# A change to a kernel

A Trainium2 kernel in raw Bass. Each change is traced through the code before it is run; then its result is given, and at the end why.

## The inputs

The reference program's inputs, by name, type and shape:

~~~text
L0_attn_x: float32 [2, 1024, 512]
L0_attn_w_qkv: float32 [512, 768]
L0_attn_w_o: float32 [512, 512]
L0_ffn_W_up: float32 [512, 512]
L0_ffn_gate_w: float32 [4, 512]
L0_ffn_expert_bias: float32 [4]
L0_ffn_lora_A: float32 [4, 8, 512]
L0_ffn_lora_B: float32 [4, 512, 8]
L1_attn_Wq: float32 [512, 512]
L1_attn_Wk: float32 [128, 512]
L1_attn_Wv: float32 [128, 512]
L1_attn_Wo: float32 [512, 512]
L1_ffn_gate_q: int32 [1792, 512]
L1_ffn_gate_absmax: float32 [14336]
L1_ffn_up_q: int32 [1792, 512]
L1_ffn_up_absmax: float32 [14336]
L1_ffn_down_q: int32 [512, 1792]
L1_ffn_down_absmax: float32 [14336]
~~~

## The kernel

This version passes the check below. Parts that the changes do not touch are left out, as marked.

~~~python
from contextlib import ExitStack
import concourse.bass as bass
from concourse import mybir
F32 = mybir.dt.float32
BF16 = mybir.dt.bfloat16
I32 = mybir.dt.int32
ALU = mybir.AluOpType
ACT = mybir.ActivationFunctionType
AX = mybir.AxisListType
P = 128
T = 2048
D = 512
KC = D // P
NT = T // P
SEQ = 1024
NB = SEQ // P
H, KV, HD = 32, 8, 16
HALF = HD // 2
QK = (H + KV) * HD
QKV = QK + KV * HD
RB = QK // P
NE, NR = 4, 8
M = 1792
# ... lines 24 to 26 left out
WAVES = 32
NEG = -1.0e30
TAKEN = -3.0e38
NTILE = 2 * NB
SCOL = [P * j * (j + 1) // 2 for j in range(NB + 1)]
# ... lines 32 to 34 left out
CREDIT = 64
# ... lines 36 to 49 left out
CHUNKS = max_chunks()
# ... lines 51 to 60 left out
GROUP_BUFFERS = 4
# ... lines 62 to 64 left out
FAR = 1000.0
def kernel_program(nc, poly, x, wqkv0, wo0, wup, gate_lora, expert_bias, lora_b, wqkv1, wo1,
                   gate_q, gate_am, up_q, up_am, down_q, down_am,
                   rope_cos, rope_sin, ident, causal, quantile, kappa, out):
    qkT = [nc.dram_tensor(f"qkT_{l}", [3, 2, QK, SEQ], BF16, kind="Internal").ap() for l in (0, 1)]
# ... lines 70 to 75 left out
    ctx = ExitStack()
    with ctx:
        sems = {}
        def sem(name):
            if name not in sems:
                sems[name] = ctx.enter_context(nc.semaphore(name))
            return sems[name]
        def sb(c, name, shape, dt=F32):
            return c.enter_context(nc.sbuf_tensor(name, shape, dt))
        resid = sb(ctx, "resid", [P, NT, D])
        identf = sb(ctx, "identf", [P, P])
# ... lines 87 to 92 stand in the diff
        def credit_dma(eng, *names):
            for n in names:
                eng.sem_inc(sem(n), ONE_DMA)
        def credit(eng, l, *names):
            for n in names:
                eng.sem_inc(sem(f"{n}_{l}"), CREDIT)
# ... lines 99 to 113 left out
        def project_buffers(c, l):
            b = {}
            for k in range(2):
# ... lines 117 to 123 left out
                b["rs", k] = sb(c, f"rs{l}{k}", [P, 1])
                b["r", k] = sb(c, f"r{l}{k}", [P, QK])
                b["parts", k] = sb(c, f"parts{l}{k}", [P, 3, RB, P], BF16)
                b["v", k] = sb(c, f"v{l}{k}", [P, KV * HD])
                b["zm", k] = sb(c, f"zm{l}{k}", [P, NE * NR])
                b["zT", k] = sb(c, f"zT{l}{k}", [NE * NR, P])
            for n in range(4):
                b["t", n] = sb(c, f"rope_t{l}{n}", [P, H + KV, HALF])
            b["d1"] = sb(c, f"d1{l}", [P, RB, P])
            b["wqkv"] = sb(c, f"wqkv{l}", [P, KC, QKV])
# ... lines 134 to 139 stand in the diff
                b["lb"] = sb(c, "lb", [NE * NR, D])
                b["bias"] = sb(c, "bias", [P, NE])
                b["rank"] = sb(c, "rank", [P, NE])
# ... lines 143 to 147 left out
        QKV_PS = banks[:, 0:2, :].rearrange("p a n -> p (a n)")
        UP_PS = banks[:, 2, :]
        TX_PS = banks[:, 3, :].rearrange("p (c n) -> p c n", c=KC)
# ... lines 151 to 156 stand in the diff
            return (i - k) * 8 * N_STORES[l]
        def project_sync(eng, l, b, wqkv):
            def s(n):
# ... lines 160 to 172 left out
            for dst, src in loads:
                eng.dma_start(dst, src).then_inc(s("weights_in"), 16)
            def body(i, pos, seq, k, last):
                eng.wait_ge(sem(f"parts_ready_{l}"), CREDIT + i + 1)
                stand_alone(eng)
                for part in range(3):
                    dst = qkT[l][part, seq].rearrange("(c p) t -> p c t", p=P)
                    eng.dma_start(dst[:, :, bass.ts(pos, P)], b["parts", k][:, part]).then_inc(s(f"stored{k}"), 16)
# ... lines 181 to 185 left out
                eng.dma_start(v_d[l][seq][bass.ts(pos, P), :], b["v", k][:, :]).then_inc(s(f"stored{k}"), 16)
                if l == 1:
                    eng.dma_start(xT_d[:, :, bass.ts(i, P)], b["xT", k][:, :, :]).then_inc(s(f"stored{k}"), 16)
                elif not (isinstance(i, int)):
                    eng.wait_ge(sem("x_used_0"), CREDIT + i + 1)
                    stand_alone(eng)
                    eng.dma_start(b["xin", k][:, :], x[bass.ts(i + 2, P), :]).then_inc(s(f"x_in{k}"), 16)
# ... lines 193 to 195 left out
        def project_tensor(pe, l, b):
            def transpose_x(i, k):
                pe.wait_ge(sem(f"xn_ready_{l}"), CREDIT + i + 1)
# ... lines 199 to 205 stand in the diff
                pe.wait_ge(sem(f"xT_ready_{l}"), CREDIT + i + 1)
                pe.wait_ge(sem(f"qkv_free_{l}"), CREDIT + i)
                for lo, hi in ((0, 512), (512, QKV)):
                    for c in range(KC):
                        mm = nc.tensor.matmul(QKV_PS[:, lo:hi], b["xT", k][:, c, :], b["wqkv"][:, c, lo:hi],
                                              start=(c == 0), stop=(c == KC - 1))
                mm.then_inc(sem(f"qkv_done_{l}"), 1)
                if l == 0:
# ... lines 214 to 217 left out
                    for c in range(KC):
                        mm = nc.tensor.matmul(GL_PS, b["xT", k][:, c, :], b["gl"][:, c, :],
                                              start=(c == 0), stop=(c == KC - 1))
                    mm.then_inc(sem("gl_done_0"), 1)
                if not last:
# ... lines 223 to 231 stand in the diff
                    pe.wait_ge(sem("zT_ready_0"), CREDIT + i + 1)
                    nc.tensor.matmul(UP_PS, b["zT", k][:, :], b["lb"][:, :], start=False,
                                     stop=True).then_inc(sem("up_done_0"), 1)
            over_tiles(pe, body)
        def project_scalar(act, l, b):
            def head(i, k):
                act.wait_ge(sem(f"var_ready_{l}"), CREDIT + i + 1)
                nc.scalar.activation(b["sd", k][:, :], b["mv", k][:, 1:2], ACT.Sqrt,
                                     bias=b["eps"][:, :]).then_inc(sem(f"sd_ready_{l}"), 1)
# ... lines 241 to 247 stand in the diff
            def body(i, pos, seq, k, last):
                if not last:
                    head(i + 1, 1 - k)
                    act.wait_ge(sem(f"qkv_done_{l}" if l else "gl_done_0"), CREDIT + i)
                    if l:
                        act.wait_ge(sem(f"stored{1 - k}_1"), ONE_DMA + slot_stores(l, i + 1, 1 - k))
                    copy_x(i + 1, 1 - k)
# ... lines 255 to 260 stand in the diff
            over_tiles(act, body)
        def project_vector(v, l, b):
            dve = nc.vector
            credit(v, l, "var_ready", "xn_ready", "qkv_free", "r_ready", "zm_ready", "tr_free",
# ... lines 265 to 267 left out
                for e in range(NE):
                    dve.memset(b["rank"][:, e:e + 1], float(NE - e))
            v.drain().then_inc(sem(f"consts_ready_{l}"), 1)
# ... lines 271 to 276 stand in the diff
                    src = b["xin", k][:, :]
                    v.wait_ge(sem(f"x_in{k}_0"), (i - k) * 8 + 16)
                else:
# ... lines 280 to 285 left out
                dve.reciprocal(b["rs", k][:, :], b["sd", k][:, :])
                v.drain()
                v.wait_ge(sem(f"x_transposed_{l}"), CREDIT + i - 1)
                dve.tensor_scalar(b["xn", k][:, :], src, b["mv", k][:, 0:1], b["rs", k][:, :],
                                  ALU.subtract, ALU.mult).then_inc(sem(f"xn_ready_{l}"), 1)
            norm(0, 0)
            def body(i, pos, seq, k, last):
# ... lines 293 to 312 left out
                if l == 0:
# ... lines 314 to 327 left out
                    dve.tensor_tensor(b["zm", k][:, :].rearrange("p (e r) -> p e r", e=NE),
                                      GL_PS[:, NE:].rearrange("p (e r) -> p e r", e=NE),
                                      b["oh"][:, :].rearrange("p (e a) -> p e a", a=1).to_broadcast([P, NE, NR]),
                                      ALU.mult).then_inc(sem("zm_ready_0"), 1)
# ... lines 332 to 334 left out
                dve.tensor_copy(b["parts", k][:, 1], b["d1"][:, :, :])
                v.drain()
                dve.tensor_tensor(b["parts", k][:, 2], b["d1"][:, :, :], b["parts", k][:, 1], ALU.subtract)
# ... lines 338 to 370 left out
        def dequantise_gate_up(pool, b):
            nc.gpsimd.memset(b["token"][:, :], 0.0)
            pool.drain()
            def load(m, c, u):
                q_d, am_d = ((gate_q, gate_am), (up_q, up_am))[m]
                k, cols = u % 2, slice(u * DQ, (u + 1) * DQ)
                pool.dma_start(b["q", k][:, :], q_d[bass.ts(c, P), cols]).then_inc(sem(f"dq_moved{k}"), 16)
                for h in range(2):
                    pool.dma_start(b["am", k][64 * h:64 * h + 64, :],
                                   am_d[bass.ds(c * 2 + h, 1), cols].to_broadcast([64, DQ])).then_inc(sem(f"dq_moved{k}"), 16)
            def tile(m, c, u, following):
# ... lines 382 to 386 left out
                dequantise(pool, nc.gpsimd, b["q", k][:, :], b["am", k][:, :], b["res", k][:, :],
                           b["sign"][:, :], b["mag"][:, :], b["acc"][:, :])
                pool.dma_start(w_d[m][bass.ds(c, 1), :, cols].rearrange("a p n -> (a p) n"),
                               b["res", k][:, :]).then_inc(sem(f"dq_moved{k}"), 16)
            load(0, 0, 0)
            for m in range(2):
                with pool.Fori(0, KC - 1) as c:
                    for u in range(4):
                        tile(m, c, u, (m, c, u + 1) if u < 3 else (m, c + 1, 0))
                for u in range(4):
# ... lines 397 to 403 stand in the diff
        SIGNS = 3 * NTEST + NB - 1
        OPENING = 2 * NTILE
        TILES = NTEST + NTILE
        WINDOW_AT = [4 + 9 * q // NTEST for q in range(NTEST)]
        STORES_AT = {NSTEP - 3: range(0, 4), NSTEP - 2: range(4, 10), NSTEP - 1: range(10, NTILE)}
# ... lines 409 to 412 left out
        def pair_buffers(c):
# ... lines 414 to 418 left out
            for k in range(2):
                b["V", k] = sb(c, f"V{k}", [P, NB, 32])
                b["NM", k] = sb(c, f"NM{k}", [P, 2, SEQ], BF16)
                b["O", k] = sb(c, f"O{k}", [P, NB, 2 * HD])
                b["OT", k] = sb(c, f"OT{k}", [P, P])
                b["rs", k] = sb(c, f"rs{k}", [P, 2, 2])
                b["parts", k] = sb(c, f"mparts{k}", [P, 4, 2, 3], BF16)
                b["rest", k] = sb(c, f"rest{k}", [P, 2, 4])
                b["turned", k] = sb(c, f"turned{k}", [6, 4 * P], BF16)
                b["S", k] = sb(c, f"S{k}", [P, 2, SCOL[NB]])
                for n in STATE:
                    b[n, k] = sb(c, f"{n}{k}", [P, 2, NB])
# ... lines 431 to 444 stand in the diff
            b["Y"] = sb(c, "Y", [P, SEQ])
            b["ones"] = sb(c, "ones", [P, P], BF16)
            b["far_below"] = sb(c, "far_below", [P, P], BF16)
# ... lines 448 to 450 left out
            b["after"] = sb(c, "after", [P, 2, NB, 8])
            b["settled"] = sb(c, "settled", [P, 2, NB])
            b["open"] = sb(c, "open", [P, 32])
            b["openT"] = sb(c, "openT", [P, 32])
            b["row"] = sb(c, "row", [P, 1])
# ... lines 456 to 461 stand in the diff
        def score_ps(x):
            return banks[:, 2 * (x % 2):2 * (x % 2) + 2, :].rearrange("p a n -> p (a n)")
        def score_T(s):
            return banks[:, 4 + s % 2, :].rearrange("p (h q) -> p h q", h=2)
        def window_tile(w, last):
            return OPENING + w * TILES - (NTILE if last else 0)
        def store_tile(w):
            return OPENING + w * TILES + NTEST
# ... lines 470 to 478 left out
        def pair_sync(eng, b):
            def load(w):
# ... lines 481 to 483 left out
                for part in range(3):
# ... lines 485 to 487 left out
                    for rep in range(3 if part < 2 else 2):
                        at = (3 * part + rep) * HD
                        eng.dma_start(b["Q", k][at:at + HD, :, :], qr).then_inc(sem(f"qk_in{k}_1"), 16)
                        at = (part + 3 * rep) * HD
                        eng.dma_start(b["K", k][at:at + HD, :], kr).then_inc(sem(f"qk_in{k}_1"), 16)
            def load_v(w):
# ... lines 494 to 497 left out
                eng.dma_start(b["V", k][:, :, 0:HD], vr[:, :, g * HD:(g + 1) * HD]).then_inc(sem(f"v_in{k}_1"), 16)
# ... lines 499 to 509 left out
            eng.dma_start(b["quant"][:, :], quantile).then_inc(sem("tables_in"), 16)
            eng.dma_start(b["kappa"][:, :], kappa).then_inc(sem("tables_in"), 16)
# ... lines 512 to 526 left out
            for k in range(2):
                eng.wait_ge(sem(f"o_out{k}_1"), ONE_DMA + 16 * WAVES // 2)
        def pair_tensor(pe, b):
            def products(x, r, j, k, lacking):
                ps = score_ps(x)
                for lo in range(0, width(j), 512):
                    hi = min(lo + 512, width(j))
                    diagonal = hi == width(j)
                    mm = nc.tensor.matmul(ps[:, lo:hi], b["Q", k][:, r, j * P:(j + 1) * P], b["K", k][:, lo:hi],
                                          start=True, stop=not (diagonal or lacking is not None))
                    if diagonal:
                        mm = nc.tensor.matmul(ps[:, j * P:(j + 1) * P], identb[:, :], causalb[:, :],
                                              start=False, stop=lacking is None)
                    if lacking is not None:
                        mm = nc.tensor.matmul(ps[:, lo:hi], b["far_below"][:, :], lacking[:, lo:hi], start=False, stop=True)
                return mm
            def stored_scores(n, w, k, first):
# ... lines 544 to 546 left out
                pe.wait_ge(sem("s_used_1"), CREDIT + first + (n - 1))
                products(n, r, j, k, None).then_inc(sem("s_done_1"), 1)
            def below(q, w, k, first):
                r, j = TESTED[q]
                pe.wait_ge(sem("s_used_1"), CREDIT + first + (q - 1))
                pe.wait_ge(sem("y_ready_1"), CREDIT + w * NTEST + (q + 1))
                products(q, r, j, k, b["y", q % 3]).then_inc(sem("s_done_1"), 1)
            def turn_max(half, w, outs):
# ... lines 555 to 557 left out
                for j in range(4):
                    mm = nc.tensor.matmul(banks[0:6, 7, j * P:(j + 1) * P], b["parts", half][:, j, :, :].rearrange("p r a -> p (r a)"),
                                          identb[:, :], start=True, stop=True)
                mm.then_inc(sem("max_in_psum_1"), 1)
            def scores(s, w, k):
                p, c = STEPS[s]
                q0, wide = columns(s)
                if c == 0:
                    pe.wait_ge(sem("mask_ready_1"), CREDIT + w * NTILE + 4 * (p + 1))
# ... lines 567 to 570 left out
                nc.tensor.matmul(out[:, :, 0:wide], b["ones"][0:3, :], b["NM", k % 2][0:3, :, q0:q0 + wide], start=True, stop=False)
                nc.tensor.matmul(out[:, :, 0:wide], b["K", k][:, c * P:(c + 1) * P], b["Q", k][:, :, q0:q0 + wide],
                                 start=False, stop=False)
                for r in range(2):
                    for j in range(q0 // P, 2 * p + 2):
                        at = j * P - q0
                        x = SCOL[j] + c * P
                        mm = nc.tensor.matmul(out[:, r, at:at + P], b["M"][:, r, x:x + P], identb[:, :],
                                              start=False, stop=(r == 1 and j == 2 * p + 1))
                mm.then_inc(sem("st_done_1"), 1)
            def values(s, w, k):
# ... lines 582 to 588 left out
                for j in range(q0 // P, 2 * p + 2):
                    for r in range(2):
                        g, at = 2 * (j - 2 * p) + r, j * P - q0
                        mm = nc.tensor.matmul(PAIR_OT[32 * g:32 * g + 32, :], b["V", k % 2][:, c, :],
                                              b["PT", slot(s)][:, r, at:at + P], start=(c == 0), stop=(c == j))
                mm.then_inc(sem("av_done_1"), 1)
            def rows(p, w, turned):
# ... lines 596 to 598 left out
                nc.tensor.transpose(PAIR_TURN, b["OT", p % 2][:, :], identf[:, :]).then_inc(sem("rows_done_1"), 1)
            def turn(w, k, before, here, following, ahead):
                b4 = (k - 1) % PAIR_BUFFERS
                for i in range(NSTEP):
# ... lines 603 to 617 left out
                    if ahead and i in STORES_AT:
                        for n in STORES_AT[i]:
                            stored_scores(n, w + 2, (k + 2) % PAIR_BUFFERS, store_tile(w))
                if before:
# ... lines 622 to 642 stand in the diff
                    else:
                        act.wait_ge(sem("t4_ready_1"), CREDIT + w * 2 + 1)
                act.wait_ge(sem("signed_1"), CREDIT + w * SIGNS + (m - 1))
                x = SCOL[j]
                nc.scalar.activation(b["junk", (m + k) % 2][:, 0:width(j)], b["S", k % 2][:, r, x:x + width(j)], ACT.Sign,
                                     bias=b["probe", k % 2][:, r, 0, j:j + 1], scale=-1.0,
                                     accum_out=b["cnt", k % 2][:, r, j:j + 1]).then_inc(sem("signed_1"), 1)
# ... lines 650 to 655 left out
            def copy_max(half, w, k):
# ... lines 657 to 659 left out
                nc.scalar.activation(b["turned", half][:, :], banks[0:6, 7, :], ACT.Copy).then_inc(sem("max_turned_1"), 1)
            def copy_out(p, w):
                act.wait_ge(sem("av_done_1"), CREDIT + w * NSTEP + LAST_STEP[p] + 1)
                act.wait_ge(sem("rows_done_1"), CREDIT + w * 4 + (p - 1))
                nc.scalar.activation(b["OT", p % 2][:, :], PAIR_OT, ACT.Copy).then_inc(sem("ot_copied_1"), 1)
            def turn(w, k, before, here, following, ahead):
                nxt = (k + 1) % PAIR_BUFFERS
                for s in range(NSTEP + 1):
                    if s < NSTEP:
                        if before:
                            exp(s, w - 1)
                            if s - 1 in LAST_STEP:
                                copy_out(LAST_STEP.index(s - 1), w - 1)
                        if here and s - 3 in TURN_AT:
# ... lines 674 to 696 stand in the diff
            probe, ends = b["probe", k][:, rs, :, 1:NB], b["ends", k][:, rs, :, :, 1:NB]
            flag, move, gap = b[f"{tmp}flag"][:, rs, :, 1:NB], b[f"{tmp}move"][:, rs, :, :, 1:NB], b[f"{tmp}gap"][:, rs, :, 1:NB]
            heads = rs.stop - rs.start
            value = probe[:, :, 1, :]
            ts(flag[:, :, 0, :], value, -FROZEN, None, ALU.is_gt)
            ts(flag[:, :, 1, :], value, FROZEN, None, ALU.is_lt)
            for end in range(2):
                tt(move[:, :, end], probe, ends[:, :, end], ALU.subtract)
# ... lines 705 to 725 left out
        def load_down(pool, b, c, k):
            cols = slice(k * D // 2, (k + 1) * D // 2)
            pool.dma_start(b["q"][:, :], down_q[bass.ts(c, P), cols]).then_inc(sem("dw_moved"), 16)
# ... lines 729 to 732 left out
        def dequantise_down(pool, b, c, k, part):
            e = nc.gpsimd
            q, am, res, sign, mag, acc = (b[n][:, :] for n in ("q", "am", "res", "sign", "mag", "acc"))
            if part == 0:
                pool.wait_ge(sem("dw_moved"), (c * 2 + k) * 64 + 48)
                e.tensor_tensor(b["token"][:, :], b["token"][:, :], b["token"][:, :], ALU.mult)
                centre(pool, e, q, sign, mag)
# ... lines 740 to 743 left out
            else:
                rescale(pool, e, am, res, sign, acc)
                pool.dma_start(wd_d[bass.ds(c, 1), :, k * D // 2:(k + 1) * D // 2].rearrange("a p n -> (a p) n"),
                               res).then_inc(sem("dw_moved"), 16)
# ... lines 748 to 754 stand in the diff
            pool.drain()
# ... lines 756 to 780 stand in the diff
                        pool.wait_ge(sem("signed_1"), CREDIT + w * SIGNS + rnd * NTEST + (r + 1) * (NB - 1))
                        stand_alone(pool)
                        g.tensor_tensor(b["probe", k][:, r, 1, 1:NB], b["excess"][:, r, 1:NB], b["cnt", k][:, r, 1:NB],
                                        ALU.subtract)
                        pool.drain()
                        bracket(pool, g, b, "p", k, slice(r, r + 1))
                        if rnd < 2:
# ... lines 788 to 801 left out
        def pair_vector(v, b):
            dve = nc.vector
            def store_scores(n, w, k, first):
                j, r = divmod(n, 2)
                x = SCOL[j]
                v.wait_ge(sem("s_done_1"), CREDIT + first + (n + 1))
                dve.tensor_scalar(b["S", k % 2][:, r, x:x + width(j)], score_ps(n)[:, 0:width(j)], 1.0, None, ALU.mult,
                                  ALU.max, accum_out=b["max", k % 2][:, r, j:j + 1]).then_inc(sem("s_used_1"), 1)
# ... lines 810 to 823 left out
            def normalise(p, w, k):
# ... lines 825 to 830 left out
                dve.tensor_tensor(b["O", k % 2][:, 2 * p:2 * p + 2, :].rearrange("p j (r d) -> p j r d", r=2), turned[:, :, :, 0:HD],
                                  b["rs", p % 2][:, :, :].rearrange("p j (r o) -> p j r o", o=1).to_broadcast([P, 2, 2, HD]),
                                  ALU.mult).then_inc(sem("o_normal_1"), 1)
            def window(w, k, first, between):
                for n in range(NTEST + 2):
# ... lines 836 to 838 left out
                    if n < NTEST:
                        r, j = TESTED[n]
                        dve.tensor_scalar(b["y", n % 3][:, 0:width(j)], b["S", k % 2][:, r, SCOL[j]:SCOL[j] + width(j)],
                                          b["probe", k % 2][:, r, 0, j:j + 1], None, ALU.is_ge, ALU.add,
                                          accum_out=b["cnt", k % 2][:, r, j:j + 1]).then_inc(sem("y_ready_1"), 1)
                    if n >= 2:
                        q = n - 2
                        r, j = TESTED[q]
                        v.wait_ge(sem("s_done_1"), CREDIT + first + (q + 1))
                        v.sem_inc(sem("below_seen"), 1)
                        dve.max(b["top8"][:, r, j, :], score_ps(q)[:, 0:width(j)]).then_inc(sem("s_used_1"), 1)
                v.drain()
            def choose(k):
                cnt, t = b["cnt", k][:, :, 1:NB], b["probe", k][:, :, 0, 1:NB]
                u1, u2, u3, u4 = (b[f"v{n}"][:, :, 1:NB] for n in range(1, 5))
# ... lines 854 to 872 left out
                    dve.tensor_reduce(b["theta"][:, r, 1:NB], pick[:, r, 1:NB, :], AX.X, ALU.add)
                v.drain()
                dve.tensor_tensor(b["theta"][:, :, 1:NB], b["theta"][:, :, 1:NB], u2, ALU.add)
                v.drain()
                for r in range(2):
                    dve.tensor_tensor(after[:, r, 1:NB, :], top[:, r, 1:NB, :], each(b["theta"][:, r, 1:NB]), ALU.is_ge)
                v.drain()
                for r in range(2):
                    dve.tensor_reduce(b["v4"][:, r, 1:NB], after[:, r, 1:NB, :], AX.X, ALU.add)
# ... lines 882 to 920 left out
            def count4(w, k):
                v.wait_ge(sem("t4_ready_1"), CREDIT + w * 2 + 2)
                for j in range(1, NB):
                    if j % 3 == 1 and j > 1:
                        v.drain()
                    dve.tensor_scalar(b["y", j % 3][:, 0:width(j)], b["S", k][:, 1, SCOL[j]:SCOL[j] + width(j)],
                                      b["probe", k][:, 1, 0, j:j + 1], None, ALU.is_ge, ALU.add,
                                      accum_out=b["cnt", k][:, 1, j:j + 1])
                v.drain()
                v.wait_ge(sem("signed_1"), CREDIT + (w + 1) * SIGNS)
                dve.tensor_tensor(b["probe", k][:, 0, 1, 1:NB], b["excess"][:, 0, 1:NB], b["cnt", k][:, 0, 1:NB], ALU.subtract)
                dve.tensor_scalar(b["probe", k][:, 1, 1, 1:NB], b["cnt", k][:, 1, 1:NB], 2.0, -2.0 * TARGET, ALU.mult, ALU.add)
                v.drain()
                bracket(v, dve, b, "v", k, slice(0, 2))
            def mask(n, w, k):
# ... lines 936 to 939 left out
                dve.tensor_scalar(b["M"][:, r, x:x + width(j)], b["S", k][:, r, x:x + width(j)], b["theta"][:, r, j:j + 1], NEG,
                                  ALU.is_lt, ALU.mult).then_inc(sem("mask_ready_1"), 1)
            def turn(w, k, before, here, following, ahead):
# ... lines 943 to 951 left out
                if here:
# ... lines 953 to 955 left out
                    for n in range(NTILE):
# ... lines 957 to 959 left out
                        if ahead and n > 0:
                            v.wait_ge(sem("mask_ready_1"), CREDIT + w * NTILE + n)
                            store_scores(n - 1, w + 2, two, store_tile(w))
                    if ahead:
                        v.wait_ge(sem("mask_ready_1"), CREDIT + w * NTILE + NTILE)
# ... lines 965 to 969 left out
            credit(v, "h", "parts_ready")
            for e in range(8):
                dve.memset(b["iota8"][:, e:e + 1], float(e))
            dve.memset(b["theta"][:, :, :], NEG / 10)
            dve.memset(b["open"][:, :], 0.0)
            dve.memset(b["ones"][:, :], 1.0)
            dve.tensor_scalar(b["far_below"][:, :], identf[:, :], NEG, None, ALU.mult)
            for k in range(2):
                dve.memset(b["V", k][:, :, HD:32], 0.0)
# ... lines 979 to 985 stand in the diff
            v.drain()
            over_turns(v, turn)
# ... lines 988 to 1003 left out
                b["rs", k] = sb(c, f"grs{k}", [P, 2, 4])
                b["parts", k] = sb(c, f"gparts{k}", [P, 4, 4, 3], BF16)
# ... lines 1006 to 1011 left out
            b["ones"] = sb(c, "gones", [P, P], BF16)
            return b
        OT_BANK = banks[:, 6, 0:2 * P]
        TURN_BANK = banks[:, 7, 0:2 * P]
# ... lines 1016 to 1022 left out
        def group_sync(eng, b):
            def load(u):
                k, seq, g = u % GROUP_BUFFERS, u // KV, u % KV
# ... lines 1026 to 1028 left out
                for part in range(3):
# ... lines 1030 to 1032 left out
                    for rep in range(3 if part < 2 else 2):
                        at = (3 * part + rep) * HD
                        eng.dma_start(b["Q", k][at:at + HD, :, :], qr).then_inc(sem(f"qk_in{k}_0"), 16)
                        at = (part + 3 * rep) * HD
                        eng.dma_start(b["K", k][at:at + HD, :], kr).then_inc(sem(f"qk_in{k}_0"), 16)
            def load_v(u):
                k, seq, g = u % 2, u // KV, u % KV
# ... lines 1040 to 1042 left out
                eng.dma_start(b["V", k][:, :, 0:HD], vr[:, :, g * HD:(g + 1) * HD]).then_inc(sem(f"v_in{k}_0"), 16)
# ... lines 1044 to 1074 left out
        def group_tensor(pe, b):
            def chunk(n, k, u):
                j, lo, wide, heads = (CHUNKS[0] + CHUNKS[1])[n]
# ... lines 1078 to 1081 left out
                for i, h in enumerate(heads):
                    at = i * wide
                    mm = nc.tensor.matmul(max_bank(n)[:, at:at + wide], b["Q", k][:, h, j * P:(j + 1) * P],
                                          b["K", k][:, lo:lo + wide], start=True, stop=not diagonal)
                    if diagonal:
                        mm = nc.tensor.matmul(max_bank(n)[:, at + wide - P:at + wide], identb[:, :], causalb[:, :],
                                              start=False, stop=True)
                mm.then_inc(sem("s_done_0"), 1)
            def turn_max(half, u, outs):
# ... lines 1091 to 1093 left out
                for j in range(4):
                    mm = nc.tensor.matmul(banks[0:12, 7, j * P:(j + 1) * P], b["parts", half][:, j, :, :].rearrange("p h a -> p (h a)"),
                                          identb[:, :], start=True, stop=True)
                mm.then_inc(sem("max_in_psum_0"), 1)
            def scores(s, k, u):
# ... lines 1099 to 1108 left out
                    nc.tensor.matmul(out[a], b["ones"][32 * a:32 * a + 3, :], b["NM", k % 2][32 * a:32 * a + 3, :, q0:q0 + wide],
                                     start=True, stop=False)
                for a in range(2):
                    mm = nc.tensor.matmul(out[a], b["K", k][:, c * P:(c + 1) * P], b["Q", k][:, 2 * a:2 * a + 2, q0:q0 + wide],
                                          start=False, stop=(c < 2 * p))
                if c >= 2 * p:
                    for a in range(2):
                        mm = nc.tensor.matmul(out[a][:, :, 0:P], causalb[:, :],
                                              identb[:, :].rearrange("p (o q) -> p o q", o=1).to_broadcast([P, 2, P]),
                                              start=False, stop=True)
                mm.then_inc(sem("st_done_0"), 1)
            def values(s, k, u):
# ... lines 1121 to 1127 left out
                for h in range(4):
                    mm = nc.tensor.matmul(OT_BANK[32 * h:32 * h + 32, 2 * P - wide:2 * P], b["V", k % 2][:, c, :],
                                          b["PT", slot(s)][:, h, 0:wide], start=(c == 0), stop=(c == 2 * p + 1))
                mm.then_inc(sem("av_done_0"), 1)
            def rows(p, u, turned):
# ... lines 1133 to 1135 left out
                for a in range(2):
                    mm = nc.tensor.transpose(TURN_BANK[:, a * P:(a + 1) * P], b["OT", p % 2][:, a * P:(a + 1) * P], identf[:, :])
                mm.then_inc(sem("rows_done_0"), 1)
# ... lines 1139 to 1176 left out
        def group_scalar(act, b):
# ... lines 1178 to 1184 left out
            def copy_max(half, k, u):
                act.wait_ge(sem("max_in_psum_0"), CREDIT + 2 * u + half + 1)
                act.wait_ge(sem(f"nm_in{half}{1 - k % 2}_0"), (u + k % 2) * 32)
                nc.scalar.activation(b["turned", half][:, :], banks[0:12, 7, :], ACT.Copy).then_inc(sem("max_turned_0"), 1)
            def copy_out(p, u):
                act.wait_ge(sem("av_done_0"), CREDIT + u * NSTEP + LAST_STEP[p] + 1)
                act.wait_ge(sem("rows_done_0"), CREDIT + u * 4 + (p - 1))
                nc.scalar.activation(b["OT", p % 2][:, :], OT_BANK, ACT.Copy).then_inc(sem("ot_copied_0"), 1)
# ... lines 1193 to 1204 left out
            for half in range(2):
                act.wait_ge(sem("max_in_psum_0"), CREDIT + half + 1)
                nc.scalar.activation(b["turned", half][:, :], banks[0:12, 7, :], ACT.Copy).then_inc(sem("max_turned_0"), 1)
            exp(0, 0, 0)
            over_units(act, unit)
        def group_vector(v, b):
            dve = nc.vector
            def largest(n, u):
                j, lo, wide, heads = (CHUNKS[0] + CHUNKS[1])[n]
                v.wait_ge(sem("s_done_0"), CREDIT + u * NCHUNK + (n + 1))
                first, last = heads[0], heads[-1] + 1
                dst = b["more"][:, first:last, j - 4:j - 3] if lo else b["max"][:, first:last, j:j + 1]
                src = max_bank(n)[:, 0:wide * len(heads)].rearrange("p (h n) -> p h n", n=wide)
                dve.tensor_reduce(dst, src, AX.X, ALU.max).then_inc(sem("max_done_0"), 1)
# ... lines 1219 to 1235 left out
            def normalise(p, k, u):
# ... lines 1237 to 1242 left out
                dve.tensor_tensor(b["O", k % 2][:, 2 * p:2 * p + 2, :].rearrange("p j (h d) -> p j h d", h=4), turned[:, :, :, 0:HD],
                                  b["rs", p % 2][:, :, :].rearrange("p j (h o) -> p j h o", o=1).to_broadcast([P, 2, 4, HD]),
                                  ALU.mult).then_inc(sem("o_normal_0"), 1)
# ... lines 1246 to 1280 left out
        def output_sync(eng, l, b, wo):
# ... lines 1282 to 1289 left out
            def store(i, k):
                if l == 1:
                    eng.wait_ge(sem("y_added_1"), CREDIT + i + 1)
                    stand_alone(eng)
                    eng.dma_start(out[bass.ts(i, P), :], b["res", k][:, :]).then_inc(sem(f"out{k}"), 16)
# ... lines 1295 to 1313 left out
        def output_tensor(pe, l, b):
            def turn(i, k):
                pe.wait_ge(sem(f"o_in{k}_{l}"), (i - k) * 8 + 16)
                pe.wait_ge(sem(f"oT_ready_{l}"), CREDIT + i - 1)
                for c in range(KC):
                    mm = nc.tensor.transpose(ot_bank(k)[:, c, :], b["o", k][:, c * P:(c + 1) * P], identf[:, :])
                mm.then_inc(sem(f"o_turned_{l}"), 1)
# ... lines 1321 to 1323 left out
            def body(i, pos, seq, k, last):
# ... lines 1325 to 1328 left out
                for c in range(KC):
                    mm = nc.tensor.matmul(banks[:, 2 + k, :], b["oT", k][:, c, :], b["wo"][:, c, :],
                                          start=(c == 0), stop=(c == KC - 1))
                mm.then_inc(sem(f"y_done_{l}"), 1)
            over_tiles(pe, body)
        def output_scalar(act, l, b):
            credit(act, l, "oT_ready")
            def body(i, pos, seq, k, last):
                act.wait_ge(sem(f"o_turned_{l}"), CREDIT + i + 1)
                act.wait_ge(sem(f"y_done_{l}"), CREDIT + i - 1)
                nc.scalar.activation(b["oT", k][:, :, :], ot_bank(k), ACT.Copy).then_inc(sem(f"oT_ready_{l}"), 1)
            over_tiles(act, body)
        def output_vector(v, l, b):
            credit(v, l, "y_added")
            def body(i, pos, seq, k, last):
# ... lines 1344 to 1346 left out
                dst = b["res", k][:, :] if l else token_tile(i)
# ... lines 1348 to 1374 left out
        def ffn_tensor(pe, b):
            credit(pe, "f", "gu_done", "down_done")
            with pe.Fori(0, TB // 2) as t:
                for k in range(2):
                    tb = t * 2 + k
                    pe.wait_ge(sem(f"ffx_in{k}"), t * 16 + 16)
                    for m in range(MC):
                        pe.wait_ge(sem(f"w_in{m // 2}"), 16 * 2)
                        pe.wait_ge(sem("h_ready_f"), CREDIT + tb * MC + (m - 1))
                        for u in range(2):
                            for c in range(KC):
                                mm = nc.tensor.matmul(banks[:, 2 * u + m % 2, :], b["w"][:, u, c, m * P:(m + 1) * P],
                                                      b["x", k][:, c, :], start=(c == 0), stop=(c == KC - 1))
                        mm.then_inc(sem("gu_done_f"), 1)
                    pe.wait_ge(sem("wd_in"), 16)
                    pe.wait_ge(sem("h_ready_f"), CREDIT + (tb + 1) * MC)
                    for a in range(TW // P):
                        pe.wait_ge(sem("down_added_f"), CREDIT + tb * (TW // P) + (a - 3))
                        for m in range(MC):
                            mm = nc.tensor.matmul(banks[:, 4 + a, :], b["h"][:, m, a * P:(a + 1) * P], b["wd"][:, m, :],
                                                  start=(m == 0), stop=(m == MC - 1))
                        mm.then_inc(sem("down_done_f"), 1)
        def ffn_scalar(act, b):
            credit(act, "f", "sil_ready")
            with act.Fori(0, TB) as tb:
                for m in range(MC):
                    act.wait_ge(sem("gu_done_f"), CREDIT + tb * MC + (m + 1))
                    act.wait_ge(sem("h_ready_f"), CREDIT + tb * MC + (m - 1))
                    nc.scalar.activation(b["sil", m % 2][:, :], banks[:, m % 2, :], ACT.Silu).then_inc(sem("sil_ready_f"), 1)
# ... lines 1404 to 1519 left out
def shape_constants():
# ... lines 1521 to 1534 left out
    quantile, kappa = np.zeros((P, NB), np.float32), np.zeros((P, NB), np.float32)
# ... lines 1536 to 1579 left out
~~~

## The check

Each version is built for the chip and then run in the instruction-level simulator with its race detector on. The run must end, and the outputs must be finite and agree with the reference within bounds. A version can fail by a data race, a semaphore race, a deadlock, NaN or inf, wrong values, a read of memory that it has not written, or a refusal by the build. The simulator fills memory that was never written with NaN and refuses most reads of bytes that still belong to an earlier tile. The race detector takes semaphore waits and drains, with what follows from them, as order. Queue order serves between TensorE's matmuls and transposes, except in the row-tile case below; on another engine it does not order a compute instruction's write after an earlier compute instruction's read, whatever the distance. It also counts as data races, when nothing orders them, two engines on one PSUM bank and 32-partition quadrant, reads included; two matmuls from different row tiles of one tiling mode into one bank and quadrant; and two Pool instructions in which different Q7 cores both read or both write the same 16 partitions, the cores being counted from each operand's start partition. A wait on an engine's compute instruction covers its earlier compute instructions. Most reads of SBUF or PSUM bytes last written under another tensor's name are refused, padding included.

## Change 1, to the kernel above

~~~diff
--- before.py
+++ after.py
@@ -87,6 +87,10 @@
         identb = sb(ctx, "identb", [P, P], BF16)
         causalf = sb(ctx, "causalf", [P, P])
         causalb = sb(ctx, "causalb", [P, P], BF16)
+        norms = sb(ctx, "norms", [P, 2, H, NB])
+        key_norms = sb(ctx, "key_norms", [P, 2, NB])
+        by_head_f = sb(ctx, "by_head_f", [P, P // HD])
+        by_head = sb(ctx, "by_head", [P, P // HD], BF16)
         banks = ctx.enter_context(nc.psum_tensor("banks", [P, 8, 512], F32))
         def stand_alone(eng):
             eng.wait_ge(sem("started"), 1)
@@ -134,6 +138,9 @@
             b["cos"] = sb(c, f"cos{l}", [P, NB, HALF])
             b["sin"] = sb(c, f"sin{l}", [P, NB, HALF])
             b["eps"] = sb(c, f"eps{l}", [P, 1])
+            if l == 1:
+                for k in range(2):
+                    b["sq", k] = sb(c, f"sq{k}", [P, RB, P], BF16)
             if l == 0:
                 b["wup"] = sb(c, "wup", [P, KC, D])
                 b["gl"] = sb(c, "gl", [P, KC, NE + NE * NR])
@@ -151,6 +158,7 @@
         TR_PS = banks[:, 4:6, :].rearrange("p a n -> p (a n)")[:, 0:QK].rearrange("p (c n) -> p c n", c=RB)
         GL_PS = banks[:, 6, 0:NE + NE * NR]
         ZT_PS = banks[0:NE * NR, 7, 0:P]
+        NORM_PS = banks[:, 6, 0:H]
         N_WEIGHTS = [9, 3]
         N_STORES = [4, 5]
         def slot_stores(l, i, k):
@@ -199,7 +207,7 @@
                 for c in range(KC):
                     mm = nc.tensor.transpose(TX_PS[:, c, :], b["xn", k][:, c * P:(c + 1) * P], identf[:, :])
                 mm.then_inc(sem(f"x_transposed_{l}"), 1)
-            credit(pe, l, "x_transposed", "qkv_done", "gl_done", "r_transposed", "z_transposed", "up_done")
+            credit(pe, l, "x_transposed", "qkv_done", "gl_done", "r_transposed", "z_transposed", "up_done", "norms_done")
             pe.wait_ge(sem(f"weights_in_{l}"), 16 * N_WEIGHTS[l])
             transpose_x(0, 0)
             def body(i, pos, seq, k, last):
@@ -223,9 +231,17 @@
                     transpose_x(i + 1, 1 - k)
                 pe.wait_ge(sem(f"r_ready_{l}"), CREDIT + i + 1)
                 pe.wait_ge(sem(f"tr_free_{l}"), CREDIT + i)
+                if l == 1:
+                    pe.wait_ge(sem("squared_1"), CREDIT + i)
                 for c in range(RB):
                     mm = nc.tensor.transpose(TR_PS[:, c, :], b["r", k][:, c * P:(c + 1) * P], identf[:, :])
                 mm.then_inc(sem(f"r_transposed_{l}"), 1)
+                if l == 1:
+                    pe.wait_ge(sem("squared_1"), CREDIT + i + 1)
+                    pe.wait_ge(sem("norms_kept_1"), CREDIT + i)
+                    for c in range(RB - 1):
+                        mm = nc.tensor.matmul(NORM_PS[:, c * 8:c * 8 + 8], b["sq", k][:, c, :], by_head[:, :], start=True, stop=True)
+                    mm.then_inc(sem("norms_done_1"), 1)
                 if l == 0:
                     pe.wait_ge(sem("zm_ready_0"), CREDIT + i + 1)
                     nc.tensor.transpose(ZT_PS, b["zm", k][:, :], identf[:, :]).then_inc(sem("z_transposed_0"), 1)
@@ -241,7 +257,7 @@
             def copy_x(i, k):
                 act.wait_ge(sem(f"x_transposed_{l}"), CREDIT + i + 1)
                 nc.scalar.activation(b["xT", k][:, :, :], TX_PS, ACT.Copy).then_inc(sem(f"xT_ready_{l}"), 1)
-            credit(act, l, "sd_ready", "xT_ready", "part1_ready", "zT_ready")
+            credit(act, l, "sd_ready", "xT_ready", "part1_ready", "zT_ready", "squared", "norms_kept")
             act.wait_ge(sem(f"consts_ready_{l}"), 1)
             head(0, 0)
             copy_x(0, 0)
@@ -255,6 +271,14 @@
                 act.wait_ge(sem(f"r_transposed_{l}"), CREDIT + i + 1)
                 act.wait_ge(sem(f"stored{k}_{l}"), ONE_DMA + slot_stores(l, i, k))
                 nc.scalar.activation(b["parts", k][:, 0], TR_PS, ACT.Copy).then_inc(sem(f"part1_ready_{l}"), 1)
+                if l == 1:
+                    act.wait_ge(sem("norms_done_1"), CREDIT + i - 1)
+                    nc.scalar.activation(b["sq", k][:, 0:RB - 1], TR_PS[:, 0:RB - 1], ACT.Square)
+                    nc.scalar.activation(b["sq", k][:, RB - 1], TR_PS[:, RB - 1], ACT.Square,
+                                         accum_out=key_norms[:, seq, bass.ds(pos, 1)]).then_inc(sem("squared_1"), 1)
+                    act.wait_ge(sem("norms_done_1"), CREDIT + i + 1)
+                    nc.scalar.activation(norms[:, seq, :, bass.ds(pos, 1)].rearrange("p h a -> p (h a)"), NORM_PS,
+                                         ACT.Copy).then_inc(sem("norms_kept_1"), 1)
                 if l == 0:
                     act.wait_ge(sem("z_transposed_0"), CREDIT + i + 1)
                     nc.scalar.activation(b["zT", k][:, :], ZT_PS, ACT.Copy).then_inc(sem("zT_ready_0"), 1)
@@ -271,6 +295,9 @@
             v.wait_ge(sem(f"weights_in_{l}"), 16 * N_WEIGHTS[l])
             if l == 0:
                 dve.tensor_copy(identb[:, :], identf[:, :])
+                dve.tensor_reduce(by_head_f[:, :], identf[:, :].rearrange("p (h d) -> p h d", d=HD), AX.X, ALU.add)
+                v.drain()
+                dve.tensor_copy(by_head[:, :], by_head_f[:, :])
                 dve.tensor_copy(causalb[:, :], causalf[:, :])
             def norm(i, k):
                 if l == 0:
@@ -397,7 +424,7 @@
                     tile(m, KC - 1, u, (m, KC - 1, u + 1) if u < 3 else (1, 0, 0) if m == 0 else None)
             for k in range(2):
                 pool.wait_ge(sem(f"dq_moved{k}"), 64 * 4 * KC)
-        STATE = ("max", "ssq", "cnt")
+        STATE = ("max", "cnt")
         PAIR_BUFFERS = 4
         TESTED = [(r, j) for r in range(2) for j in range(1, NB)]
         NTEST = len(TESTED)
@@ -431,14 +458,13 @@
                 b["probe", k] = sb(c, f"probe{k}", [P, 2, 2, NB])
                 b["ends", k] = sb(c, f"ends{k}", [P, 2, 2, 2, NB])
                 b["junk", k] = sb(c, f"junk{k}", [P, SEQ], BF16)
-                b["squares", k] = sb(c, f"squares{k}", [P, SEQ], BF16)
             for n in range(RING):
                 b["PT", n] = sb(c, f"PT{n}", [P, 2, 2 * P])
             for e in "pv":
                 b[f"{e}flag"] = sb(c, f"{e}flag", [P, 2, 2, NB])
                 b[f"{e}move"] = sb(c, f"{e}move", [P, 2, 2, 2, NB])
                 b[f"{e}gap"] = sb(c, f"{e}gap", [P, 2, 2, NB])
-            for n in ["v1", "v2", "v3", "v4", "theta", "half", "minus", "excess"]:
+            for n in ["v1", "v2", "v3", "v4", "theta", "minus", "excess"]:
                 b[n] = sb(c, n, [P, 2, NB])
             for k in range(3):
                 b["y", k] = sb(c, f"y{k}", [P, SEQ], BF16)
@@ -456,6 +482,11 @@
             b["any"] = sb(c, "any", [1, 1], I32)
             b["quant"] = sb(c, "quant", [P, NB])
             b["kappa"] = sb(c, "kappa", [P, NB])
+            for n in range(3):
+                b["guess", n] = sb(c, f"guess{n}", [P, WAVES, 2, NB])
+                b["table", n] = sb(c, f"table{n}", [P, NB])
+            b["by_tile"] = sb(c, "by_tile", [P, KV, 2, NB], BF16)
+            b["so_far"] = sb(c, "so_far", [P, KV, 2, NB])
             return b
         PAIR_OT = banks[:, 6, 0:P]
         PAIR_TURN = banks[:, 7, 0:P]
@@ -622,21 +653,17 @@
                     rows(3, w - 1, 2 * w + (2 if here else 0))
             credit(pe, 1, "s_done", "st_done", "av_done", "rows_done", "max_in_psum")
             pe.wait_ge(sem("att_consts_1"), 1)
+            nc.tensor.matmul(PAIR_OT, b["ones"][:, :], b["by_tile"][:, :, :, :].rearrange("p g s j -> p (g s j)"),
+                             start=True, stop=True).then_inc(sem("key_sums_1"), 1)
             for w in range(2):
                 for n in range(NTILE):
                     stored_scores(n, w, w, w * NTILE)
             over_turns(pe, turn)
         def pair_scalar(act, b):
-            def square(n, w, k, first):
-                j, r = divmod(n, 2)
-                m = n - 2
-                act.wait_ge(sem("s_used_1"), CREDIT + first + (n + 1))
-                act.wait_ge(sem("squared_1"), CREDIT + w * NTEST + (m - 1))
-                x = SCOL[j]
-                nc.scalar.activation(b["squares", m % 2][:, 0:j * P], b["S", k % 2][:, r, x:x + j * P], ACT.Square,
-                                     accum_out=b["ssq", k % 2][:, r, j:j + 1]).then_inc(sem("squared_1"), 1)
-            def sign(m, w, k):
+            def sign(m, w, k, first):
                 rnd, (r, j) = m // NTEST, TESTED[m % NTEST]
+                if rnd == 0:
+                    act.wait_ge(sem("s_used_1"), CREDIT + first + 2 * j + r + 1)
                 if j == 1:
                     if rnd < 3:
                         act.wait_ge(sem("t_ready_1"), CREDIT + w * 6 + rnd * 2 + (r + 1))
@@ -674,23 +701,18 @@
                             copy_max(TURN_AT.index(s - 3), w, k)
                     if following:
                         for m in range(2 * s, 2 * s + 2):
-                            sign(m, w + 1, nxt)
+                            sign(m, w + 1, nxt, NTILE if isinstance(w, int) and w == 0 else store_tile(w - 1))
                 for j in range(1, NB):
-                    if ahead:
-                        for r in range(2):
-                            square(2 * j + r, w + 2, k, store_tile(w))
                     if following:
-                        sign(3 * NTEST + j - 1, w + 1, nxt)
+                        sign(3 * NTEST + j - 1, w + 1, nxt, None)
                 if before:
                     copy_out(3, w - 1)
-            credit(act, 1, "p_ready", "max_turned", "ot_copied", "signed", "squared")
+            credit(act, 1, "p_ready", "max_turned", "ot_copied", "signed")
             act.wait_ge(sem("att_consts_1"), 1)
-            for n in range(2, NTILE):
-                square(n, 0, 0, 0)
+            act.wait_ge(sem("sums_ready_1"), 1)
+            nc.scalar.activation(norms[:, :, :, :], norms[:, :, :, :], ACT.Sqrt, scale=1.0 / HD).then_inc(sem("roots_ready_1"), 1)
             for m in range(SIGNS):
-                sign(m, 0, 0)
-            for n in range(2, NTILE):
-                square(n, 1, 1, NTILE)
+                sign(m, 0, 0, 0)
             over_turns(act, turn)
         def bracket(eng, e, b, tmp, k, rs):
             ts, tt = e.tensor_scalar, e.tensor_tensor
@@ -748,7 +770,6 @@
         def pair_gpsimd(pool, b, dw):
             g = nc.gpsimd
             credit(pool, 1, "t_ready", "t4_ready")
-            g.memset(b["half"][:, :, :], 0.5)
             g.memset(b["minus"][:, :, :], -1.0)
             for j in range(1, NB):
                 g.memset(b["excess"][:, :, j:j + 1], float(width(j) - 2 * TARGET))
@@ -756,25 +777,28 @@
             pool.wait_ge(sem("att_consts_1"), 1)
             pool.wait_ge(sem("tables_in"), 32)
             g.tensor_scalar(b["kappa"][:, :], b["kappa"][:, :], FAR, 1.0, ALU.mult, ALU.mult)
+            g.tensor_scalar(b["table", 0][:, :], b["quant"][:, :], 1.0, 1.0, ALU.mult, ALU.mult)
+            pool.drain()
+            for n, op in ((1, ALU.subtract), (2, ALU.add)):
+                g.tensor_tensor(b["table", n][:, :], b["quant"][:, :], b["kappa"][:, :], op)
+            pool.drain()
+            pool.wait_ge(sem("roots_ready_1"), 1)
+            for n in range(3):
+                g.tensor_tensor(b["guess", n][:, :, :, :].rearrange("p w r j -> p (w r) j"), norms[:, :, :, :].rearrange("p s h j -> p (s h) j"),
+                                b["table", n][:, :].rearrange("p (a j) -> p a j", a=1).to_broadcast([P, 2 * WAVES, NB]), ALU.mult)
             pool.drain()
             def wave(w, k, c):
+                pool.wait_ge(sem("mask_ready_1"), CREDIT + (w - 2) * NTILE + 1)
+                stand_alone(pool)
+                probe, ends = b["probe", k], b["ends", k]
+                def guess(n):
+                    return b["guess", n][:, bass.ds(w, 1), :, :].rearrange("p a r j -> p (a r) j")
+                g.tensor_copy(probe[:, :, 0, :], guess(0))
+                for end in range(2):
+                    g.tensor_copy(ends[:, :, end, 0, :], guess(1 + end))
+                    g.memset(ends[:, :, end, 1, :], (2 - 4 * end) * FAR)
+                pool.drain()
                 for r in range(2):
-                    rs = slice(r, r + 1)
-                    pool.wait_ge(sem("squared_1"), CREDIT + w * NTEST + (NTEST - 1 + r))
-                    stand_alone(pool)
-                    u1 = b["pmove"][:, rs, 0, 0, 1:NB]
-                    far = b["pmove"][:, rs, 0, 1, 1:NB]
-                    probe, ends = b["probe", k][:, rs, :, 1:NB], b["ends", k][:, rs, :, :, 1:NB]
-                    g.tensor_tensor(u1, b["ssq", k][:, rs, 1:NB], b["half"][:, rs, 1:NB], ALU.pow)
-                    for end in range(2):
-                        g.memset(ends[:, :, end, 1, :], (2 - 4 * end) * FAR)
-                    pool.drain()
-                    for dst, tab in ((probe[:, :, 0, :], "quant"), (far, "kappa")):
-                        g.tensor_tensor(dst, u1, b[tab][:, 1:NB].rearrange("p (a n) -> p a n", a=1), ALU.mult)
-                    pool.drain()
-                    for end, op in enumerate((ALU.subtract, ALU.add)):
-                        g.tensor_tensor(ends[:, :, end, 0, :], probe[:, :, 0, :], far, op)
-                    pool.drain()
                     pool.sem_inc(sem("t_ready_1"), 1)
                 for rnd in range(3):
                     for r in range(2):
@@ -979,7 +1003,22 @@
             v.drain()
             for k in range(2):
                 dve.memset(b["V", k][:, :, HD:HD + 1], 1.0)
+            dve.tensor_tensor(b["by_tile"][:, :, :, :].rearrange("p g s j -> p g (s j)"),
+                              by_head[:, :].rearrange("p (g a) -> p g a", a=1).to_broadcast([P, KV, 2 * NB]),
+                              key_norms[:, :, :].rearrange("p (a s) j -> p a (s j)", a=1).to_broadcast([P, KV, 2 * NB]), ALU.mult)
             v.drain().then_inc(sem("att_consts_1"), 1)
+            so_far, tiles = b["so_far"], PAIR_OT.rearrange("p (g s j) -> p g s j", g=KV, s=2)
+            dve.memset(so_far[:, :, :, 0:1], 0.0)
+            v.wait_ge(sem("key_sums_1"), 1)
+            for j in range(1, NB):
+                v.drain()
+                dve.tensor_tensor(so_far[:, :, :, j], so_far[:, :, :, j - 1], tiles[:, :, :, j - 1], ALU.add)
+            v.drain()
+            for s in range(2):
+                heads = norms[:, s].rearrange("p (g h) j -> p g h j", g=KV)
+                dve.tensor_tensor(heads, heads, so_far[:, :, s, :].rearrange("p g (a j) -> p g a j", a=1).to_broadcast([P, KV, H // KV, NB]),
+                                  ALU.mult)
+            v.drain().then_inc(sem("sums_ready_1"), 1)
             for w in range(2):
                 for n in range(NTILE):
                     store_scores(n, w, w, w * NTILE)
~~~

### Trace

1. Hunks in order.
 - New SBUF: `norms` [128,2,32,8], `key_norms` [128,2,8], `by_head_f`, `by_head`; `sq` k=0,1 [128,5,128] BF16 for layer 1.
 - `NORM_PS` = bank 6, columns 0 to 31.
 - PE projection: credit `norms_done`, wait on `squared_1`, four new matmuls into bank 6.
 - ACT projection: credits `squared`, `norms_kept`; two Square reads of `TR_PS` (banks 4 and 5), one copy of `NORM_PS`.
 - DVE projection: builds `by_head` in layer 0.
 - Pair phase: `ssq`, `squares`, `half` and `square()` go; `guess`, `table`, `by_tile`, `so_far` come; PE matmul into `PAIR_OT` (bank 6) with `key_sums_1`; `sign` waits on `s_used_1`; ACT takes a root (`roots_ready_1`); Pool `wave` takes its start from `guess`; DVE forms `by_tile`, `so_far` and scales `norms` (`sums_ready_1`).

2. Shapes of the norms. QK = 40*16 = 640, so RB = 5; chunks 0 to 3 are the 32 query heads and chunk 4 the 8 key heads. The stationary `b["sq", k][:, c, :]` is [128 features, 128 tokens] and `by_head` is [128, 8], so the product is [tokens, 8] at columns 8c. For c = 0..3 that fills 32 columns, as `NORM_PS` has. `by_head_f` sums identity columns over d in groups of 16, giving 1 where feature p is in head h. `accum_out=key_norms[:, seq, bass.ds(pos, 1)]` is one sum over 128 tokens per feature. The shapes agree, and both matmul operands are BF16.

3. Do the new projection semaphores deadlock? CREDIT = 64. At i = 0, PE passes `squared_1 >= 64` on the credit, transposes, and increments `r_transposed_1`. ACT copies part 0, passes `norms_done_1 >= 63`, squares, and makes `squared_1` 65. PE passes `squared_1 >= 65` and `norms_kept_1 >= 64`, multiplies, and makes `norms_done_1` 65. ACT passes `norms_done_1 >= 65`, copies, and makes `norms_kept_1` 65. At i = 7, PE needs `squared_1` 71 before its transposes and 72 after; ACT gives 71 in trip 6 and 72 in this one. At i = 15 the last values are 80 all round. PE's `transpose_x(i + 1, ...)` precedes the ring, and ACT's `copy_x(i + 1, ...)` precedes its own part, so neither is waited for inside it. No cycle appears.

4. Is `sq` protected? ACT writes slot k at tile i; the last reader was PE's matmul at tile i-2, and `norms_done_1 >= CREDIT + i - 1` covers i-2. The first Square carries no increment, but the second one's increment covers the earlier ACT instruction. `NORM_PS` is written by PE after `norms_kept_1 >= CREDIT + i` and read by ACT after `norms_done_1 >= CREDIT + i + 1`. In layer 1 `GL_PS` is not used. Bank 6 is handed over properly.

5. Who else touches banks 4 and 5 while ACT squares? The ACT sequence is: `activation(b["parts", k][:, 0], TR_PS, ACT.Copy).then_inc(sem(f"part1_ready_{l}"), 1)`, then a wait already met by the previous tiles, then `activation(b["sq", k][:, 0:RB - 1], TR_PS[:, 0:RB - 1], ACT.Square)` and the Square of `TR_PS[:, RB - 1]`. The first reads bank 4 (columns 0 to 511), the second bank 5.

 On DVE, `tr_free` is among the credits of `project_vector`, and PE waits `tr_free_{l} >= CREDIT + i` before it rewrites `TR_PS`. So DVE is a reader of `TR_PS`. The printed code names the value: `parts[:, 1]` is a copy of `d1`, and `parts[:, 2]` is `d1` minus `parts[:, 1]`. For a three-part split `d1` must be the transposed r minus `parts[:, 0]`, so it is read from `TR_PS` once `part1_ready` is up. The lines forming `d1`, 332 to 334, are left out, but they are unchanged, and the layer-1 diff adds nothing to DVE's body.

6. Does anything order that DVE read against the Squares? Released by the copy's increment, DVE reads banks 4 and 5 while ACT goes to its Squares.
 - DVE before Square: ACT would have to wait for `tr_free_1` at i + 1, or for something following it. Its only wait between the copy and the Squares is `norms_done_1 >= CREDIT + i - 1`, which concerns tile i-2.
 - Square before DVE: DVE would have to wait for `squared_1` or `norms_kept_1` at i + 1, or for something following them. Only PE waits on those in the diff, and as `norms_kept_1` is new and `squared_1` was previously incremented only in the pair phase, no unchanged DVE line of the projection can use either for this.
 - Indirectly: PE joins both only before the next tile's transposes, `tr_free_1 >= 64 + i` and `squared_1 >= 64 + i`, which orders the next write but not the two readers with each other.
 With i = 0: `part1_ready_1` becomes 65, DVE begins on partitions 0 to 127 of banks 4 and 5, and ACT begins the Square on bank 4 across the same partitions. The Trainium skill's PSUM page states that ScalarE reading with VectorE reading in one bank and quadrant raises the collision and returns wrong data. The check counts such reads as a data race. This follows from the first layer-1 tile.

7. Pair setup. DVE writes `by_tile` before the drain that raises `att_consts_1`; PE waits for it, multiplies ones into `PAIR_OT` (8*2*8 = 128 columns), and raises `key_sums_1`. DVE sums under that wait with drains between tiles: j = 1 takes tile 0, j = 7 takes tile 6. Then `norms` is scaled in place, `sums_ready_1` rises after a drain, ACT takes the root, and Pool waits for `roots_ready_1`. PE's next writes to bank 6 need exponentials, which on ACT follow `sums_ready_1`. This chain is ordered.

8. Pair buffers. `guess` is indexed [w, r, j]; 2*32 rows agree with `norms` viewed as (s h) = 64. In `wave`, at w = 0, `mask_ready_1 >= 64 - 32 + 1` holds on a credit, if that credit is made in the left-out lines. At w = 2 it needs the first mask of wave 0, which comes after wave 0's probes have been used. `sign` in round 0 waits for `first + 2*j + r + 1`, the count of tile n = 2j + r in `s_used_1`; w = 1 takes `NTILE`, and later ones `store_tile(w - 1)`, as `store_scores` uses. Column 0 of `norms` becomes 0, which is finite.

9. Space: the pair phase gains about 6 KiB for `guess` and loses two 2 KiB `squares` and some small tiles. The total cannot be formed from the printed lines.

10. Weighing. The rings of waits close, the shapes fit, and the pair setup is ordered. The ACT Squares of `TR_PS` against DVE's read of the same banks stand unordered in every layer-1 tile, on every schedule the semaphores allow. The likely report is a data race on PSUM banks 4 or 5 between the Scalar and Vector engines. For this race, what remains uncertain is the wording of the left-out `d1` lines.

Verdict before the run: it fails with a data race (chance of passing: 6 in 100).

### Result

The version failed with a data race.

~~~text
PsumBankConflict: PSUM bank conflict (core 0): DVE READ(banks) and the earlier Activation READ(banks) both use PSUM bank 4, partitions 0-31, and nothing orders them: the earlier instruction is Activation instruction #502 and engine DVE is only synchronized with Activation instructions through #501.
Prior Instruction I-12108 : ACT Activation wait:S[norms_done_1]>=R[Activation_tmp_12105] out=[dt.bfloat16@sq0_set:[[640, 128], [1, 512]]] in=[dt.float32@banks_set+2048:[[4096, 128], [1, 512]], 0, 1, 0] func=ActivationFunctionType.Square 
Current Instruction I-16780 : DVE TensorTensor wait:S[part1_ready_1]>=R[DVE_tmp_16751] out=[dt.float32@d11_set:[[640, 128], [1, 640]]] in=[dt.float32@banks_set+2048:[[4096, 128], [1, 640]], dt.bfloat16@parts10_set:[[1920, 128], [1, 640]]] op=AluOpType.subtract 
~~~

## Trying a fix

Step 6 found it: the DVE subtract into `d11`, released by `part1_ready_1`, and Activation #502, the first Square, read bank 4 unordered. ACT needs DVE's release before squaring. `tr_free_1` at `CREDIT + i + 1` likely supplies it and keeps the Squares on float32 input.

~~~diff
--- before.py
+++ after.py
@@ -274,4 +274,5 @@
                 if l == 1:
                     act.wait_ge(sem("norms_done_1"), CREDIT + i - 1)
+                    act.wait_ge(sem("tr_free_1"), CREDIT + i + 1)
                     nc.scalar.activation(b["sq", k][:, 0:RB - 1], TR_PS[:, 0:RB - 1], ACT.Square)
                     nc.scalar.activation(b["sq", k][:, RB - 1], TR_PS[:, RB - 1], ACT.Square,
~~~

Both Squares now follow DVE's release of tile i, which needs only the ACT copy issued before the new wait, so no cycle appears. PE already trusts `tr_free_1` with the same count. The increment likely sits on the `d1` subtract in the left-out lines; that place is the main risk there. The race may also have hidden a fault in the pair phase, such as a buffer reused too early or a missing `mask_ready` credit. Chance of passing: 80 in 100.

The patched version passed the check.

The run confirms that `tr_free_1` at `CREDIT + i + 1` follows DVE's read, a guess at left-out lines, and that no deadlock results; the patched version was not run on a chip. The patch cures the fault and gives up the overlap of the Squares with that read. A DVE wait on `squared_1` would be another place.

## Why change 1 failed

The rule is in the check and the Trainium skill's PSUM page: two engines on one bank and quadrant conflict where nothing orders them, reads included. Before the change ACT's printed read of `TR_PS` was the copy into `parts`, and its increment put DVE's read behind it.

A chip would be harmed where the reads overlap: that page measured such pairs raising `PSUM_COLLISION`, with mostly wrong data read. This kernel on a chip: not run.

The trace in hindsight. Step 6 decided it, and its first alternative, an ACT wait for `tr_free_1` at i + 1, is what the patched version adds.

Recounted, and holding: in step 3 `squared_1` is 71 and 72 around i = 7 and 80 after i = 15; in step 4 `norms_done_1` at 64 + i - 1 covers tile i-2; in step 9 `guess` takes 3 × 2 KiB.

Step 5 rested on left-out lines for the forming of `d1`. The message settles that doubt: it shows the subtract with `banks` and `parts10` as inputs. Step 8's `mask_ready_1` credit and step 9's space total could not be read from the printed lines either; the patched version leaves the pair phase as the change made it, was built and ran through it. The trace named no second fault, and none showed.

Step 8 mixes two meanings of w. Where w is the wave, as in its "w = 1 takes `NTILE`", later waves take `store_tile(w - 2)`; the `store_tile(w - 1)` of the code counts w as the turn, whose signs are for wave w + 1. The code itself agrees with `store_scores`, which stores wave w + 2 at `store_tile(w)`.

To carry over. When a second read of a PSUM bank is added after the increment that hands the bank to another engine, look for waits, direct or through other engines, that order the new read against that engine's access, in either direction; read against read on one bank and quadrant conflicts too.
